# Free-slot semaphores for the two output staging buffers, seeded during the setup blocks of the attention and MLP phases

A Trainium2 kernel in raw Bass, reviewed for correctness before it was run.

## The reference

~~~python
import numpy as np
import jax
import jax.numpy as jnp
def _softmax(x, axis=-1):
    return jax.nn.softmax(x, axis=axis)
def _gelu(x):
    return jax.nn.gelu(x, approximate=True)
def _silu(x):
    return jax.nn.silu(x)
def _sigmoid(x):
    return jax.nn.sigmoid(x)
def _layernorm(x, axis=-1, eps=1e-05):
    m = jnp.mean(x, axis=axis, keepdims=True)
    v = jnp.var(x, axis=axis, keepdims=True)
    return (x - m) / jnp.sqrt(v + eps)
def _scatter_add(tgt, idx, src, axis=0):
    return tgt.at[idx].add(src)
def _segment_sum(src, seg, n):
    return jax.ops.segment_sum(src, seg, n)
kernel_name = 'mk_metaformer_d1_conv_nchw384_r2_16ce35'
def setup_inputs(seed: int=0):
    np.random.seed(seed)
    _w = jnp.asarray
    def _rec_inputs():
        import jax
        import jax.numpy as jnp
        _gk = jax.random.key(seed)
        x = -0.0001538 + 1 * jax.random.normal(jax.random.fold_in(_gk, 1), (16, 192, 32, 32), jnp.float32)
        return x
    x = _rec_inputs()
    def _L0_conv_setup():
        import jax, jax.numpy as jnp
        import numpy as np
        NUM_HEADS = 8
        EPS = 1e-12
        def _l2norm(t):
            n = jnp.sqrt(jnp.sum(t * t, axis=-1, keepdims=True))
            return t / jnp.maximum(n, EPS)
        key = jax.random.key(seed)
        ks = jax.random.split(key, 4)
        B, C, H, W = (16, 192, 32, 32)
        x = jax.random.normal(ks[0], (B, C, H, W), dtype=jnp.float32)
        temperature = jnp.ones((NUM_HEADS, 1, 1), dtype=jnp.float32)
        qkv_w = jax.random.normal(ks[1], (3 * C, C), dtype=jnp.float32) * (1.0 / np.sqrt(C))
        qkv_b = jnp.zeros((3 * C,), dtype=jnp.float32)
        proj_w = jax.random.normal(ks[2], (C, C), dtype=jnp.float32) * (1.0 / np.sqrt(C))
        proj_b = jnp.zeros((C,), dtype=jnp.float32)
        return {'x': x, 'temperature': temperature, 'qkv_w': qkv_w, 'qkv_b': qkv_b, 'proj_w': proj_w, 'proj_b': proj_b}
    _L0_conv_all = _L0_conv_setup()
    _L0_conv_in = {k: v for k, v in _L0_conv_all.items() if k in ('temperature', 'qkv_w', 'qkv_b', 'proj_w', 'proj_b')}
    del _L0_conv_all
    def _L0_ffn_setup():
        import jax, jax.numpy as jnp
        import numpy as np
        NUM_EXPERTS = 4
        TOP_K = 2
        DIM = 192
        HID = 4 * DIM
        key = jax.random.key(seed)
        ks = jax.random.split(key, 5)
        B, S = (16, 1024)
        scale_in = 1.0 / np.sqrt(DIM)
        scale_hid = 1.0 / np.sqrt(HID)
        return {'x': jax.random.normal(ks[0], (B, S, DIM), dtype=jnp.float32), 'gate_w': jax.random.normal(ks[1], (DIM, NUM_EXPERTS), dtype=jnp.float32) * scale_in, 'gate_b': jnp.zeros((NUM_EXPERTS,), dtype=jnp.float32), 'w1': jax.random.normal(ks[2], (NUM_EXPERTS, DIM, HID), dtype=jnp.float32) * scale_in, 'b1': jnp.zeros((NUM_EXPERTS, HID), dtype=jnp.float32), 'w2': jax.random.normal(ks[3], (NUM_EXPERTS, HID, DIM), dtype=jnp.float32) * scale_hid, 'b2': jnp.zeros((NUM_EXPERTS, DIM), dtype=jnp.float32)}
    _L0_ffn_all = _L0_ffn_setup()
    _L0_ffn_in = {k: v for k, v in _L0_ffn_all.items() if k in ('gate_w', 'gate_b', 'w1', 'b1', 'w2', 'b2')}
    del _L0_ffn_all
    return {'x': x, 'L0_conv_temperature': _L0_conv_in['temperature'], 'L0_conv_qkv_w': _L0_conv_in['qkv_w'], 'L0_conv_qkv_b': _L0_conv_in['qkv_b'], 'L0_conv_proj_w': _L0_conv_in['proj_w'], 'L0_conv_proj_b': _L0_conv_in['proj_b'], 'L0_ffn_gate_w': _L0_ffn_in['gate_w'], 'L0_ffn_gate_b': _L0_ffn_in['gate_b'], 'L0_ffn_w1': _L0_ffn_in['w1'], 'L0_ffn_b1': _L0_ffn_in['b1'], 'L0_ffn_w2': _L0_ffn_in['w2'], 'L0_ffn_b2': _L0_ffn_in['b2']}
def reference(x, L0_conv_temperature, L0_conv_qkv_w, L0_conv_qkv_b, L0_conv_proj_w, L0_conv_proj_b, L0_ffn_gate_w, L0_ffn_gate_b, L0_ffn_w1, L0_ffn_b1, L0_ffn_w2, L0_ffn_b2):
    import jax
    import jax.numpy as jnp
    def _L0_conv_ref(x, temperature, qkv_w, qkv_b, proj_w, proj_b):
        import jax, jax.numpy as jnp
        import numpy as np
        NUM_HEADS = 8
        EPS = 1e-12
        def _l2norm(t):
            n = jnp.sqrt(jnp.sum(t * t, axis=-1, keepdims=True))
            return t / jnp.maximum(n, EPS)
        B, C, H, W = x.shape
        nH = NUM_HEADS
        hd = C // nH
        N = H * W
        x_flat = x.reshape(B, C, N).transpose(0, 2, 1)
        qkv = x_flat @ qkv_w.T + qkv_b
        qkv = qkv.reshape(B, N, 3, nH, hd).transpose(2, 0, 3, 1, 4)
        q, k, v = (qkv[0], qkv[1], qkv[2])
        q = _l2norm(q)
        k = _l2norm(k)
        attn = jnp.einsum('bhnd,bhmd->bhnm', q, k) * temperature
        attn = jax.nn.softmax(attn, axis=-1)
        out = jnp.einsum('bhnm,bhmd->bhnd', attn, v)
        out = out.transpose(0, 2, 1, 3).reshape(B, N, C)
        out = out @ proj_w.T + proj_b
        return out.transpose(0, 2, 1).reshape(B, C, H, W)
    def _L0_ffn_ref(x, gate_w, gate_b, w1, b1, w2, b2):
        import jax, jax.numpy as jnp
        import numpy as np
        NUM_EXPERTS = 4
        TOP_K = 2
        DIM = 192
        HID = 4 * DIM
        scores = jnp.einsum('bsd,de->bse', x, gate_w) + gate_b
        probs = jax.nn.softmax(scores, axis=-1)
        topk_vals, topk_idx = jax.lax.top_k(probs, TOP_K)
        mask = jnp.sum(jax.nn.one_hot(topk_idx, NUM_EXPERTS, dtype=probs.dtype), axis=-2)
        masked = probs * mask
        masked = masked / (jnp.sum(masked, axis=-1, keepdims=True) + 1e-09)
        h = jax.nn.gelu(jnp.einsum('bsd,edh->ebsh', x, w1) + b1[:, None, None, :], approximate=False)
        y = jnp.einsum('ebsh,ehd->ebsd', h, w2) + b2[:, None, None, :]
        out = jnp.einsum('bse,ebsd->bsd', masked, y)
        return out
    def _gn(v, G=32, eps=1e-05):
        B_, C_, H_, W_ = v.shape
        g = v.reshape(B_, G, C_ // G, H_, W_)
        m = jnp.mean(g, axis=(2, 3, 4), keepdims=True)
        s = jnp.var(g, axis=(2, 3, 4), keepdims=True)
        return ((g - m) / jnp.sqrt(s + eps)).reshape(v.shape)
    def _ln_c(v, eps=1e-06):
        m = jnp.mean(v, axis=1, keepdims=True)
        s = jnp.var(v, axis=1, keepdims=True)
        return (v - m) / jnp.sqrt(s + eps)
    def _ln_t(v, eps=1e-05):
        m = jnp.mean(v, axis=-1, keepdims=True)
        s = jnp.var(v, axis=-1, keepdims=True)
        return (v - m) / jnp.sqrt(s + eps)
    def _to_tokens(v):
        B_, C_, H_, W_ = v.shape
        return v.reshape(B_, C_, H_ * W_).transpose(0, 2, 1)
    def _from_tokens(t, like):
        B_, C_, H_, W_ = like.shape
        return t.transpose(0, 2, 1).reshape(B_, C_, H_, W_)
    x = x + _L0_conv_ref(_ln_c(x), L0_conv_temperature, L0_conv_qkv_w, L0_conv_qkv_b, L0_conv_proj_w, L0_conv_proj_b)
    t = _to_tokens(x)
    t = t + _L0_ffn_ref(_ln_t(t), L0_ffn_gate_w, L0_ffn_gate_b, L0_ffn_w1, L0_ffn_b1, L0_ffn_w2, L0_ffn_b2)
    x = _from_tokens(t, x)
    return x
_drawn_inputs = setup_inputs
def setup_inputs(seed=0):
    import zlib
    import numpy as np
    out = dict(_drawn_inputs(seed))
    spreads = {'L0_conv_temperature': (1.0, 0.2),
     'L0_conv_qkv_b': (0.0, 0.1),
     'L0_conv_proj_b': (0.0, 0.1),
     'L0_ffn_gate_b': (0.0, 0.1),
     'L0_ffn_b1': (0.0, 0.1),
     'L0_ffn_b2': (0.0, 0.1)}
    factors = {}
    for name, (base, spread) in spreads.items():
        noise = np.random.default_rng([zlib.crc32(name.encode()), seed]).standard_normal(out[name].shape)
        drawn = base * np.exp(spread * noise) if base else spread * noise
        out[name] = jnp.asarray(drawn.astype(out[name].dtype))
    for name, factor in factors.items():
        out[name] = (out[name] * factor).astype(out[name].dtype)
    return out
~~~

## The kernel before

This version passed the check below.

Parts that the change does not touch are left out, as marked.

~~~python
from contextlib import ExitStack
import concourse.bass as bass
from concourse import mybir
F32 = mybir.dt.float32
F16 = mybir.dt.float16
I32 = mybir.dt.int32
ALU = mybir.AluOpType
ACT = mybir.ActivationFunctionType
AX = mybir.AxisListType
B, C, NTOK = 16, 192, 1024
NH, HD = 8, 24
P = 128
HC = C // 2
NT = NTOK // P
HALF = 512
QKV = 3 * C
QCOLS = QKV // 2
NE, HID = 4, 4 * C
NK = HID // P
WSCALE = 64.0
EXP_RANGE = 60.0
KROWS = 4 * HD + 1
GH = NH // 2
UNITS = NH * NT
PRING = 8
QRING = 4
LN1_EPS, LN2_EPS, NORM_EPS = 1e-6, 1e-5, 1e-12
MAGIC = 1597463007.0
PRODUCTS = [(0, 0, P), (1, 1, P), (2, 2, P), (0, 3, P), (1, 4, 64)]
# ... lines 30 to 74 left out
JOBS = unit_jobs()
NPRE = sum(k not in "abc" for js in JOBS.values() for k, _ in js)
NPOST = sum(k in "abc" for js in JOBS.values() for k, _ in js)
PRE_STEPS = 103
POST_STEPS = 8
def job_base(img):
    if isinstance(img, int) and img <= 0:
        return NPRE * (img + 1)
    if isinstance(img, int) and img == B:
        return job_base(B - 1) + NPOST
    return 2 * NPRE + (NPRE + NPOST) * (img - 1)
def has_pre(img):
    return not isinstance(img, int) or img + 1 < B
def has_post(img):
    return not isinstance(img, int) or img >= 1
def jobs_at(img, u):
    return [(k, t) for k, t in JOBS.get(u, []) if (has_post(img) if k in "abc" else has_pre(img))]
# ... lines 92 to 99 left out
def attention_phase(nc, ctx, x, temp, qkv_w, qkv_b, proj_w, proj_b, x1_tokens):
    def sb(name, shape, dt=F32):
        return ctx.enter_context(nc.sbuf_tensor(name, shape, dt))
    def sem(name):
        return ctx.enter_context(nc.semaphore(name))
    x_img = x.rearrange("b (k c) h w -> b c k (h w)", k=2)
    x1_img = x1_tokens.rearrange("(b t p) c -> b p t c", p=P, t=NT)
    ident = sb("ident", [P, P])
    ident16 = sb("ident16", [P, P], F16)
# ... lines 109 to 123 left out
    xn_split = sb("xn_split", [P, 2, 2 * C], F16)
    xn_t = sb("xn_t", [P, 2, 3, P], F16)
    qk = sb("qk", [P, NT, 2 * NH, HD])
    qk_sq = sb("qk_sq", [P, 2 * NH, HD])
    sumsq = sb("sumsq", [P, NT, 2 * NH])
    inv_norm = sb("inv_norm", [P, NT, 2 * NH])
    tmp128 = sb("tmp128", [P, NT * 2 * NH])
    qk_split = sb("qk_split", [P, QRING, 2 * NH, 4, HD], F16)
    v_aug = sb("v_aug", [P, 2, NT, NH, 32])
    stacks = sb("stacks", [KROWS, 2, 2, NH, NTOK], F16)
    probs = sb("probs", [P, PRING, NTOK])
    o_sb = sb("o_sb", [P, 2, 2, NTOK])
    o_norm = sb("o_norm", [P, 2, C])
    o_rec = sb("o_rec", [P, NH])
    o_t = sb("o_t", [HC, 2, 2, P])
    x1 = sb("x1", [P, NT, C])
    flat = probs[:, :, :].rearrange("p r n -> p (r n)")
    w_src = flat[0:HC, 0:6 * 2 * C].rearrange("p (j c) -> p j c", j=6)
    p_src = flat[0:HC, 2304:2304 + 2 * C].rearrange("p (j c) -> p j c", j=2)
    w_f32 = flat[:, 3072:3072 + 3 * QKV].rearrange("p (s n) -> p s n", s=3)
    ps_s = ctx.enter_context(nc.psum_tensor("ps_s", [P, 2, 2, HALF], F32))
    ps_o = ctx.enter_context(nc.psum_tensor("ps_o", [P, 2, HALF], F32))
    ps_m = ctx.enter_context(nc.psum_tensor("ps_m", [P, 2, HALF], F32))
    s_const = sem("s_const")
    s_zero = sem("s_zero")
    s_wload = sem("s_wload")
    s_bload = sem("s_bload")
    s_wt = sem("s_wt")
    s_wt_free = sem("s_wt_free")
    s_setup = sem("s_setup")
    with nc.Block() as block:
        @block.sync
        def _(sp):
            wv = qkv_w.rearrange("(j r) c -> r j c", r=HC)
            sp.dma_start(w_src[:, :, 0:C], wv).then_inc(s_wload, 16)
            sp.dma_start(w_src[:, :, C:2 * C], wv).then_inc(s_wload, 16)
            sp.dma_start(p_src, proj_w.rearrange("(j r) c -> r j c", r=HC)).then_inc(s_wload, 16)
            sp.dma_start(bias_qkv[:, :], qkv_b.rearrange("(a n) -> a n", a=1).to_broadcast([P, QKV])).then_inc(s_bload, 16)
            sp.dma_start(bias_proj[:, :], proj_b.rearrange("(a n) -> a n", a=1).to_broadcast([P, C])).then_inc(s_bload, 16)
            sp.dma_start(temps[:, :], temp.rearrange("h a b -> (a b) h").to_broadcast([P, NH])).then_inc(s_bload, 16)
        @block.gpsimd
        def _(pool):
            pool.memset(ident[:, :], 0.0).then_inc(s_zero, 1)
            pool.memset(ident16[:, :], 0.0).then_inc(s_zero, 1)
            pool.wait_ge(s_zero, 2)
            for m in (ident, ident16):
                pool.affine_select(out=m[:, :], in_=m[:, :], compare_op=ALU.not_equal, fill=1.0, base=0,
                                   pattern=[[-1, P]], channel_multiplier=1).then_inc(s_const, 1)
            own = Steps(pool, s_const, 2)
            own.now(pool.memset(v_aug[:, :, :, :, HD:HD + 1], 1.0))
            own.now(pool.memset(v_aug[:, :, :, :, HD + 1:32], 0.0))
            for par in range(2):
                own.now(pool.memset(stacks[KROWS - 1:KROWS, par, 0, :, :], 1.0))
        @block.tensor
        def _(pe):
            pe.wait_ge(s_const, 1)
            pe.wait_ge(s_wload, 48)
            n = 0
            for s, lo in ((0, 0), (1, P), (2, 64)):
                for j in range(6):
                    if n >= 2:
                        pe.wait_ge(s_wt_free, n - 1)
                    pe.transpose(ps_m[:, n % 2, 0:HC], w_src[:, j, lo:lo + P], ident[0:HC, 0:HC]).then_inc(s_wt, 1)
                    n += 1
            for k in range(2):
                for j in range(2):
                    pe.wait_ge(s_wt_free, n - 1)
                    pe.transpose(ps_m[0:HC, n % 2, 0:HC], p_src[:, j, k * HC:(k + 1) * HC],
                                 ident[0:HC, 0:HC]).then_inc(s_wt, 1)
                    n += 1
        @block.vector
        def _(dve):
            st = Steps(dve, s_setup)
            n = 0
            for s in range(3):
                for j in range(6):
                    dve.wait_ge(s_wt, n + 1)
                    dve.tensor_scalar(w_f32[:, s, j * HC:(j + 1) * HC], ps_m[:, n % 2, 0:HC], WSCALE, None,
                                      ALU.mult).then_inc(s_wt_free, 1)
# ... lines 203 to 207 left out
                                    ps_m[0:HC, n % 2, 0:HC]).then_inc(s_wt_free, 1)
                    n += 1
            dve.wait_ge(s_wt_free, n)
            st.now(dve.tensor_copy(w_qkv[:, 0:3, :], w_f32))
            st.now(dve.tensor_tensor(w_qkv[:, 3, :], w_f32[:, 0, :], w_qkv[:, 0, :], ALU.subtract))
            st.now(dve.tensor_tensor(w_qkv[0:64, 4, :], w_f32[0:64, 1, :], w_qkv[0:64, 1, :], ALU.subtract))
            dve.wait_ge(s_bload, 48)
            st.now(dve.tensor_scalar(shift[:, 0, :], temps[:, :], -1.0, None, ALU.mult))
            st.now(dve.tensor_tensor(shift[:, 1, :], shift[:, 0, :], temps[:, :], ALU.max))
            st.now(dve.tensor_scalar(shift[:, 0, :], shift[:, 1, :], -EXP_RANGE, 0.0, ALU.add, ALU.max))
            st.now(dve.tensor_scalar(shift[:, 1, :], shift[:, 0, :], -1.0, None, ALU.mult))
            for par in range(2):
                st.now(dve.tensor_copy(stacks[KROWS - 1:KROWS, par, 1, :, :],
                                       shift[KROWS - 1:KROWS, 1, :].unsqueeze(2).to_broadcast([1, NH, NTOK])))
    s_x = sem("s_x")
    s_job = sem("s_job")
    s_job_done = sem("s_job_done")
    s_xn = sem("s_xn")
    s_qk = sem("s_qk")
    s_scores = sem("s_scores")
    s_probs = sem("s_probs")
    s_pv = sem("s_pv")
    s_o = sem("s_o")
    s_pre = sem("s_pre")
    s_post = sem("s_post")
    s_x1_out = sem("s_x1_out")
    def sp_image(sp, img):
        if not isinstance(img, int) or img + 2 < B:
            sp.wait_ge(s_job, job_base(img) + job_index(img, ("x", NT - 1)) + 1)
            nxt = img + 2 if isinstance(img, int) else (img + 2) % B
            sp.dma_start(x_in[:, :, :], x_img[nxt]).then_inc(s_x, 16)
        if has_post(img):
            sp.wait_ge(s_job_done, job_base(img) + job_index(img, ("c", NT - 1)) + 1)
            sp.dma_start(x1_img[img - 1], x1[:, :, :]).then_inc(s_x1_out, 16)
    def scores(pe, img, par, u):
        g, m, j = u // (UNITS // 2), u % (UNITS // 2) // GH, u % GH
        h = g * GH + j
        if u == 0:
            pe.wait_ge(s_job_done, job_base(img))
        if not (isinstance(img, int) and UNITS * img + u < 2):
            pe.wait_ge(s_probs, UNITS * img + (u - 1))
        for f in range(2):
            mm = pe.matmul(ps_s[:, u % 2, f, :], stacks[:, par, 1, h, m * P:(m + 1) * P],
                           stacks[:, par, 0, h, f * HALF:(f + 1) * HALF], start=True, stop=True)
        mm.then_inc(s_scores, 1)
    def pv(pe, img, par, k):
        p, f = k // 2, k % 2
        g, m = p // (UNITS // 4), p % (UNITS // 4) // 2
        if f == 0:
            pe.wait_ge(s_probs, UNITS * img + 2 * p + 2)
        if p % (UNITS // 4) == 0 and not (isinstance(img, int) and img == 0 and g == 0):
            pe.wait_ge(s_o, 4 * img + 2 * g + f - 1)
        for u in (2 * p, 2 * p + 1):
            j = u % GH
            mm = pe.matmul(ps_o[32 * j:32 * j + 32, f, :], v_aug[:, par, m, g * GH + j, :],
                           probs[:, u % PRING, f * HALF:(f + 1) * HALF], start=(m == 0), stop=(m == NT - 1))
        mm.then_inc(s_pv, 1)
    def products(pe, out, slot, cols):
        for i, (c, w, rows) in enumerate(PRODUCTS):
            mm = pe.matmul(out, xn_t[0:rows, slot, c, :], w_qkv[0:rows, w, cols], start=(i == 0), stop=(i == 4))
        return mm
    def pe_job(pe, img, par, base, n, job):
        kind, t = job
        bank = ps_m[:, n % 2, :]
        if not (isinstance(img, int) and img == -1 and n < 2):
            pe.wait_ge(s_job_done, base + n - 1)
        tile = slice(t * P, (t + 1) * P)
# ... lines 275 to 324 left out
    def act_image(act, img):
        for u in range(UNITS):
            act.wait_ge(s_scores, UNITS * img + u + 1)
            if not (isinstance(img, int) and UNITS * img + u < PRING):
                act.wait_ge(s_pv, UNITS * img + 2 * ((u - PRING) // 2) + 2)
            act.activation(probs[:, u % PRING, :], ps_s[:, u % 2, :, :].rearrange("p f n -> p (f n)"),
# ... lines 331 to 334 left out
    def dve_job(dve, img, par, base, n, job, pre, post):
        kind, t = job
        bank = ps_m[:, n % 2, :]
        dve.wait_ge(s_job, base + n + 1)
        if not (isinstance(img, int) and img == -1 and n == 0):
            dve.wait_ge(s_job_done, base + n)
        nxt = 1 - par
# ... lines 342 to 348 left out
                split_rows(dve, img, t + 2, pre)
        elif kind == "u":
            dve.scalar_tensor_tensor(qk[:, t, :, :].rearrange("p h d -> p (h d)")[:, 0:QCOLS], bank[:, 0:QCOLS],
                                     1.0 / WSCALE, bias_qkv[:, 0:QCOLS], ALU.mult, ALU.add).then_inc(s_job_done, 1)
        elif kind == "v":
            dve.scalar_tensor_tensor(v_aug[:, nxt, t, :, 0:HD], bank[:, HC:HC + C].rearrange("p (h d) -> p h d", d=HD),
                                     1.0 / WSCALE, bias_qkv[:, 2 * C:QKV].rearrange("p (h d) -> p h d", d=HD),
                                     ALU.mult, ALU.add)
            dve.scalar_tensor_tensor(qk[:, t, :, :].rearrange("p h d -> p (h d)")[:, QCOLS:2 * C], bank[:, 0:HC],
                                     1.0 / WSCALE, bias_qkv[:, QCOLS:2 * C], ALU.mult, ALU.add).then_inc(s_job_done, 1)
            dve.wait_ge(s_job_done, base + n + 1)
            pre.now(dve.tensor_tensor(qk_sq[:, :, :], qk[:, t, :, :], qk[:, t, :, :], ALU.mult))
            pre.now(dve.tensor_reduce(sumsq[:, t, :], qk_sq[:, :, :], AX.X, ALU.add))
        elif kind in "qk":
            dve.tensor_copy(stacks[0:4 * HD, nxt, "qk".index(kind), :, t * P:(t + 1) * P],
                            bank.bitcast(F16)[0:4 * HD, :].rearrange("p (h n) -> p h n", h=NH)).then_inc(s_job_done, 1)
        elif kind == "a":
            o = bank[:, 0:2 * P].rearrange("p (h d) -> p h d", d=32)
            post.now(dve.reciprocal(o_rec[:, :], o[:, :, HD]))
            dve.tensor_tensor(o_norm[:, t % 2, :].rearrange("p (h d) -> p h d", d=HD), o[:, :, 0:HD],
                              o_rec[:, :].unsqueeze(2).to_broadcast([P, NH, HD]), ALU.mult).then_inc(s_job_done, 1)
        elif kind == "b":
            dve.tensor_copy(o_t[:, t % 2, :, :].rearrange("p k n -> p (k n)"),
                            bank[0:HC, 0:2 * P]).then_inc(s_job_done, 1)
        else:
            if t == 0 and not (isinstance(img, int) and img == 1):
                dve.wait_ge(s_x1_out, 16 * (img - 1))
            dve.tensor_tensor(x1[:, t, :], bank[:, 0:C], x_res[:, nxt, t, :], ALU.add).then_inc(s_job_done, 1)
            if has_pre(img):
                dve.wait_ge(s_job_done, base + n + 1)
                residual(dve, nxt, t, pre)
    def residual(dve, nxt, t, pre):
        pre.now(dve.tensor_tensor(x_res[:, nxt, t, :], x_tok[:, t, :], bias_proj[:, :], ALU.add))
    def split_rows(dve, img, t, pre):
        if t > 0:
            dve.wait_ge(s_xn, NT * (img + 1) + t)
        pre.now(dve.tensor_scalar(xn[:, :], x_tok[:, t, :], mean[:, t:t + 1], rstd[:, t:t + 1],
                                  ALU.subtract, ALU.mult))
        pre.now(dve.tensor_copy(xn_split[:, t % 2, 0:C], xn[:, :]))
        dve.tensor_tensor(xn_split[:, t % 2, C:2 * C], xn[:, :], xn_split[:, t % 2, 0:C],
                          ALU.subtract).then_inc(s_xn, 1)
    def split_heads(dve, img, t, pre):
        s = t % QRING
        pre.now(dve.tensor_tensor(qk[:, t, :, :], qk[:, t, :, :],
                                  inv_norm[:, t, :].unsqueeze(2).to_broadcast([P, 2 * NH, HD]), ALU.mult))
        q, k = qk[:, t, 0:NH, :], qk[:, t, NH:2 * NH, :]
        q2 = q.unsqueeze(2).to_broadcast([P, NH, 2, HD])
        k2 = k.unsqueeze(2).to_broadcast([P, NH, 2, HD])
        qs, ks = qk_split[:, s, 0:NH, :, :], qk_split[:, s, NH:2 * NH, :, :]
        pre.mark(dve.tensor_copy(qs[:, :, 0:4:2, :], q2))
        pre.now(dve.tensor_copy(ks[:, :, 0:2, :], k2))
        pre.mark(dve.tensor_tensor(qs[:, :, 1:4:2, :], q2, qs[:, :, 0:4:2, :], ALU.subtract))
# ... lines 401 to 412 left out
    def dve_image(dve, img, par, attend=True):
        base, n = job_base(img), 0
        pre = Steps(dve, s_pre, PRE_STEPS * (img + 1))
        post = Steps(dve, s_post, POST_STEPS * (img - 1))
        if has_pre(img) and not (isinstance(img, int) and img == -1):
            dve.wait_ge(s_xn, NT * (img + 1))
            dve.wait_ge(s_qk, NT * (img + 1))
        for u in range(UNITS):
# ... lines 421 to 427 left out
            if has_pre(img):
# ... lines 429 to 431 left out
                        split_rows(dve, img, t, pre)
                if u == 36:
                    norms_qk(dve, pre)
                if 37 <= u < 37 + QRING:
                    split_heads(dve, img, u - 37, pre)
                if u >= 44 and (u - 44) % 2 == 0 and (u - 44) // 2 + QRING < NT:
                    split_heads(dve, img, (u - 44) // 2 + QRING, pre)
        if has_pre(img) and not has_post(img):
            for t in range(NT):
                residual(dve, 1 - par, t, pre)
        if has_post(img):
            assert post.n == POST_STEPS, post.n
        if has_pre(img):
            assert pre.n == PRE_STEPS, pre.n
    with nc.Block() as block:
        @block.sync
        def _(sp):
            sp.dma_start(x_in[:, :, :], x_img[0]).then_inc(s_x, 16)
            sp_image(sp, -1)
            sp_image(sp, 0)
            with sp.Fori(0, B // 2 - 1) as i:
                for k in range(2):
                    sp_image(sp, i * 2 + 1 + k)
            sp_image(sp, B - 1)
            sp_image(sp, B)
            sp.wait_ge(s_x1_out, 16 * B)
        @block.tensor
        def _(pe):
            pe_image(pe, -1, 1, attend=False)
            pe_image(pe, 0, 0)
            with pe.Fori(0, B // 2 - 1) as i:
                for k in range(2):
                    pe_image(pe, i * 2 + 1 + k, 1 - k)
            pe_image(pe, B - 1, 1)
            pe_image(pe, B, 0, attend=False)
        @block.scalar
        def _(act):
            act_image(act, 0)
            with act.Fori(0, B // 2 - 1) as i:
                for k in range(2):
                    act_image(act, i * 2 + 1 + k)
            act_image(act, B - 1)
        @block.vector
        def _(dve):
            dve_image(dve, -1, 1, attend=False)
            dve_image(dve, 0, 0)
            with dve.Fori(0, B // 2 - 1) as i:
                for k in range(2):
                    dve_image(dve, i * 2 + 1 + k, 1 - k)
            dve_image(dve, B - 1, 1)
            dve_image(dve, B, 0, attend=False)
BT = 4
BTOK = BT * P
NBLK = B * NTOK // BTOK
STEPS = NE * NK
LAG = 2
HBUF, HSPLIT = 3, 4
MLP_PRE_STEPS = 58
SPLIT_STEPS = 7
F_AT, N_AT, G_AT = 4, 10, 14
EXP_AT, GATE_AT = 16, 17
def mlp_jobs_at(blk, n):
    post = not isinstance(blk, int) or blk >= 1
    pre = not isinstance(blk, int) or blk + 1 < NBLK
    jobs = []
    if post and F_AT <= n < F_AT + BT:
# ... lines 498 to 503 left out
def mlp_job_base(blk):
    if isinstance(blk, int) and blk <= 0:
        return (BT + 1) * (blk + 1)
    if isinstance(blk, int) and blk == NBLK:
        return mlp_job_base(blk - 1) + BT
    return 2 * (BT + 1) + (2 * BT + 1) * (blk - 1)
def mlp_phase(nc, ctx, x1_tokens, gate_w, gate_b, w1, b1, w2, b2, out):
    def sb(name, shape, dt=F32):
        return ctx.enter_context(nc.sbuf_tensor(name, shape, dt))
    def sem(name):
        return ctx.enter_context(nc.semaphore(name))
# ... lines 515 to 535 left out
    xn = sb("m_xn", [P, BT, C])
    xn_split = sb("m_xn_split", [P, BT, 2 * C], F16)
    xn_t = sb("m_xn_t", [P, 2, 3, BTOK], F16)
    h_f32 = sb("h_f32", [P, HBUF, BTOK])
    h_split = sb("h_split", [P, HSPLIT, 2, BTOK], F16)
    acc = sb("acc", [P, 2, BT, C])
    logits = sb("logits", [P, BT, NE])
    top = sb("top", [P, BT])
    expo = sb("expo", [P, BT, NE])
    prob = sb("prob", [P, BT, NE])
    beats = sb("beats", [P, BT, NE, NE])
    ties = sb("ties", [P, BT, NE, NE])
    rank = sb("rank", [P, BT, NE])
    total = sb("total", [P, BT])
    gates = sb("gates", [P, 2, BT, NE])
    gates_w = sb("gates_w", [P, 2, BT, NE])
    y_out = sb("y_out", [HC, 2, BTOK])
    ps_h = ctx.enter_context(nc.psum_tensor("ps_h", [P, HBUF, BTOK], F32))
    ps_y = ctx.enter_context(nc.psum_tensor("ps_y", [P, 2, 2, 512], F32))
    ps_j = ctx.enter_context(nc.psum_tensor("ps_j", [P, 512], F32))
    s_zero, s_const = sem("m_zero"), sem("m_const")
    s_wl = [sem(f"m_w1_load{e}") for e in range(2)]
    s_bl = sem("m_b_load")
    s_b1 = sem("m_b1")
    s_setup = sem("m_setup")
    with nc.Block() as block:
        @block.sync
        def _(sp):
            for e in range(NE):
                if e >= 2:
                    sp.wait_ge(s_setup, SPLIT_STEPS * (e - 1))
                for s, (lo, hi, at) in enumerate(((0, P, 0), (P, C, 0), (64, C, 0))):
                    sp.dma_start(stage1[at:at + hi - lo, e % 2, s, :], w1[e, lo:hi, :]).then_inc(s_wl[e % 2], 16)
                sp.dma_start(stage1[64:P, e % 2, 1, :], w1[e, 0:64, :]).then_inc(s_wl[e % 2], 16)
                sp.dma_start(stage2[:, e % 2, :, :], w2[e].rearrange("(k p) c -> p k c", p=P)).then_inc(s_wl[e % 2], 16)
        @block.scalar
        def _(act):
            for s, (lo, hi) in enumerate(((0, P), (P, C), (64, C))):
                act.dma_start(stage_g[0:hi - lo, s, :], gate_w[lo:hi, :]).then_inc(s_bl, 16)
            act.dma_start(stage_g[64:P, 1, :], gate_w[0:64, :]).then_inc(s_bl, 16)
            act.dma_start(stage_b[:, :], b1.rearrange("e (k p) -> (e k) p", p=P)).then_inc(s_bl, 16)
            act.dma_start(bias2[:, :, :], b2.rearrange("(a e) c -> a e c", a=1).to_broadcast([P, NE, C])).then_inc(s_bl, 16)
            act.dma_start(bias_g[:, :], gate_b.rearrange("(a e) -> a e", a=1).to_broadcast([P, NE])).then_inc(s_bl, 16)
        @block.gpsimd
        def _(pool):
            pool.memset(ident[:, :], 0.0).then_inc(s_zero, 1)
            pool.memset(ident16[:, :], 0.0).then_inc(s_zero, 1)
            pool.memset(lower[:, :, :], 0.0).then_inc(s_zero, 1)
            pool.wait_ge(s_zero, 3)
            for m in (ident, ident16):
                pool.affine_select(out=m[:, :], in_=m[:, :], compare_op=ALU.not_equal, fill=1.0, base=0,
                                   pattern=[[-1, P]], channel_multiplier=1).then_inc(s_const, 1)
            own = Steps(pool, s_const, 2)
            for i in range(1, NE):
                own.now(pool.memset(lower[:, i, 0:i], 1.0))
        @block.tensor
        def _(pe):
            pe.wait_ge(s_const, 1)
            pe.wait_ge(s_bl, 16 * 7)
            pe.transpose(ps_j[:, 0:NE * NK], stage_b[:, :], ident[0:NE * NK, 0:NE * NK]).then_inc(s_b1, 1)
        @block.vector
        def _(dve):
            st = Steps(dve, s_setup)
            def split(src, parts, lows):
                st.now(dve.tensor_scalar(src, src, WSCALE, None, ALU.mult))
                st.now(dve.tensor_copy(parts, src))
                for a, hi, lo in lows:
                    st.mark(dve.tensor_tensor(lo, a, hi, ALU.subtract))
                st.wait(st.n)
            for e in range(NE):
                dve.wait_ge(s_wl[e % 2], 80 * (e // 2 + 1))
                a = stage1[:, e % 2, :, :]
                split(a, w1_sb[:, e, 0:3, :], [(a[:, 0, :], w1_sb[:, e, 0, :], w1_sb[:, e, 3, :]),
                                               (a[0:64, 1, :], w1_sb[0:64, e, 1, :], w1_sb[0:64, e, 4, :])])
                a = stage2[:, e % 2, :, :]
                split(a, w2_sb[:, e, 0, :, :], [(a, w2_sb[:, e, 0, :, :], w2_sb[:, e, 1, :, :])])
            dve.wait_ge(s_bl, 16 * 7)
            a = stage_g[:, :, :]
            split(a, wg_sb[:, 0:3, :], [(a[:, 0, :], wg_sb[:, 0, :], wg_sb[:, 3, :]),
                                        (a[0:64, 1, :], wg_sb[0:64, 1, :], wg_sb[0:64, 4, :])])
            dve.wait_ge(s_b1, 1)
            dve.tensor_copy(bias1[:, :], ps_j[:, 0:NE * NK])
    s_x1 = sem("m_x1")
    s_job = sem("m_job")
    s_job_done = sem("m_job_done")
    s_xn = sem("m_xn")
    s_w1 = sem("m_h")
    s_gelu = sem("m_gelu")
    s_h = sem("m_hsplit")
    s_w2 = sem("m_y")
    s_acc = sem("m_acc")
    s_logit = sem("m_logit")
    s_exp = sem("m_exp")
    s_acc0 = sem("m_acc0")
    s_out = sem("m_out")
    s_pre = sem("m_pre")
    s_own = sem("m_own")
    def first(blk):
        return isinstance(blk, int) and blk == -1
    def sp_block(sp, blk, img, half):
        if not isinstance(blk, int) or blk >= 1:
            sp.wait_ge(s_job_done, mlp_job_base(blk) + BT)
            sp.dma_start(out_img[img][:, :, half * BTOK:(half + 1) * BTOK], y_out[:, :, :]).then_inc(s_out, 16)
        if not isinstance(blk, int) or blk + 2 < NBLK:
            nxt = blk + 2 if isinstance(blk, int) else (blk + 2) % NBLK
            sp.wait_ge(s_acc0, blk + 2)
            sp.dma_start(x1_in[:, :, :], x1_blk[nxt]).then_inc(s_x1, 16)
    def first_product(pe, blk, par, n):
        e, k = n // NK, n % NK
        if n == 0:
            pe.wait_ge(s_job_done, mlp_job_base(blk))
        if not (isinstance(blk, int) and STEPS * blk + n < HBUF):
            pe.wait_ge(s_gelu, STEPS * blk + n - HBUF + 1)
        for i, (c, w, rows) in enumerate(PRODUCTS):
            mm = pe.matmul(ps_h[:, n % HBUF, :], w1_sb[0:rows, e, w, k * P:(k + 1) * P], xn_t[0:rows, par, c, :],
                           start=(i == 0), stop=(i == 4))
        mm.then_inc(s_w1, 1)
    def second_product(pe, blk, n):
        e, k = n // NK, n % NK
        pe.wait_ge(s_h, STEPS * blk + n + 1)
        if k == 0 and not (isinstance(blk, int) and NE * blk + e < 2):
            pe.wait_ge(s_acc, NE * blk + e - 1)
        for t in range(BT):
# ... lines 659 to 665 left out
    def pe_mlp_job(pe, blk, par, base, j, job):
        kind, t = job
        if not (first(blk) and j == 0):
            pe.wait_ge(s_job_done, base + j)
        if kind == "f":
# ... lines 671 to 686 left out
    def pe_block(pe, blk, par, main=True):
        base, j = mlp_job_base(blk), 0
        for n in range(STEPS):
            if main:
                first_product(pe, blk, par, n)
            if n >= LAG and main:
                second_product(pe, blk, n - LAG)
            elif n < LAG and (not isinstance(blk, int) or blk >= 1):
                second_product(pe, blk - 1, STEPS - LAG + n)
            for job in mlp_jobs_at(blk, n):
                pe_mlp_job(pe, blk, par, base, j, job)
                j += 1
    def act_block(act, blk, main=True):
        for n in range(STEPS):
            if main:
                act.wait_ge(s_w1, STEPS * blk + n + 1)
                if not (isinstance(blk, int) and STEPS * blk + n < HBUF):
                    act.wait_ge(s_h, STEPS * blk + n - HBUF + 1)
                act.activation(h_f32[:, n % HBUF, :], ps_h[:, n % HBUF, :], ACT.Gelu, bias=bias1[:, n:n + 1],
                               scale=1.0 / WSCALE).then_inc(s_gelu, 1)
            if n == EXP_AT and (not isinstance(blk, int) or blk + 1 < NBLK):
                act.wait_ge(s_logit, blk + 2)
                act.activation(expo[:, :, :], logits[:, :, :], ACT.Exp).then_inc(s_exp, 1)
    def split_hidden(dve, blk, n, own):
        dve.wait_ge(s_gelu, STEPS * blk + n + 1)
        if not (isinstance(blk, int) and STEPS * blk + n < HSPLIT):
            dve.wait_ge(s_w2, STEPS * blk + n - HSPLIT + 1)
        own.now(dve.tensor_copy(h_split[:, n % HSPLIT, 0, :], h_f32[:, n % HBUF, :]))
        dve.tensor_tensor(h_split[:, n % HSPLIT, 1, :], h_f32[:, n % HBUF, :], h_split[:, n % HSPLIT, 0, :],
                          ALU.subtract).then_inc(s_h, 1)
    def add_expert(dve, blk, par, e, own):
        dve.wait_ge(s_w2, STEPS * blk + (e + 1) * NK)
        for t in range(BT):
            ins = dve.scalar_tensor_tensor(acc[:, par, t, :], ps_y[:, e % 2, t // 2, (t % 2) * C:(t % 2 + 1) * C],
                                           gates_w[:, par, t, e:e + 1], acc[:, par, t, :], ALU.mult, ALU.add)
            if t < BT - 1:
                own.mark(ins)
        ins.then_inc(s_acc, 1)
        dve.wait_ge(s_acc, NE * blk + e + 1)
    def mlp_dve_job(dve, blk, par, base, j, job, pre):
        kind, t = job
        dve.wait_ge(s_job, base + j + 1)
        if not (first(blk) and j == 0):
            dve.wait_ge(s_job_done, base + j)
        if kind == "f":
            if t == 0 and not (isinstance(blk, int) and blk == 1):
                dve.wait_ge(s_out, 16 * (blk - 1))
            dve.tensor_copy(y_out[:, :, t * P:(t + 1) * P],
                            ps_j[0:HC, 0:2 * P].rearrange("p (k n) -> p k n", k=2)).then_inc(s_job_done, 1)
        elif kind == "n":
            dve.tensor_copy(xn_t[:, 1 - par, :, t * P:(t + 1) * P],
                            ps_j[:, :].bitcast(F16)[:, 0:3 * P].rearrange("p (k n) -> p k n", k=3)).then_inc(s_job_done, 1)
        else:
            dve.scalar_tensor_tensor(logits[:, :, :], ps_j[:, 0:BT * NE].rearrange("p (t e) -> p t e", e=NE),
                                     1.0 / WSCALE, bias_g[:, :].unsqueeze(1).to_broadcast([P, BT, NE]),
                                     ALU.mult, ALU.add).then_inc(s_job_done, 1)
            dve.wait_ge(s_job_done, base + j + 1)
            pre.now(dve.tensor_reduce(top[:, :], logits[:, :, :], AX.X, ALU.max))
            dve.tensor_tensor(logits[:, :, :], logits[:, :, :], top[:, :].unsqueeze(2).to_broadcast([P, BT, NE]),
                              ALU.subtract).then_inc(s_logit, 1)
    def gate_weights(dve, blk, nxt, pre):
        dve.wait_ge(s_exp, blk + 2)
        dve.wait_ge(s_logit, blk + 2)
        bc = lambda v: v.unsqueeze(2).to_broadcast([P, BT, NE])
        pre.now(dve.tensor_reduce(total[:, :], expo[:, :, :], AX.X, ALU.add))
        pre.now(dve.reciprocal(total[:, :], total[:, :]))
        pre.now(dve.tensor_tensor(prob[:, :, :], expo[:, :, :], bc(total[:, :]), ALU.mult))
        p_i = prob[:, :, :].unsqueeze(3).to_broadcast([P, BT, NE, NE])
        p_j = prob[:, :, :].unsqueeze(2).to_broadcast([P, BT, NE, NE])
        pre.mark(dve.tensor_tensor(beats[:, :, :, :], p_j, p_i, ALU.is_gt))
        pre.now(dve.tensor_tensor(ties[:, :, :, :], p_j, p_i, ALU.is_equal))
        pre.now(dve.tensor_tensor(ties[:, :, :, :], ties[:, :, :, :],
# ... lines 759 to 779 left out
    def dve_block(dve, blk, par, main=True):
        base, j = mlp_job_base(blk), 0
        has_pre = not isinstance(blk, int) or blk + 1 < NBLK
        has_post = not isinstance(blk, int) or blk >= 1
        nxt = 1 - par
        pre = Steps(dve, s_pre, MLP_PRE_STEPS * (blk + 1))
# ... lines 786 to 788 left out
        for n in range(STEPS):
# ... lines 790 to 795 left out
            if has_pre:
# ... lines 797 to 805 left out
                if n == 6:
                    if not first(blk):
                        dve.wait_ge(s_xn, blk + 1)
                    for t in range(BT):
# ... lines 810 to 813 left out
                    pre.now(dve.tensor_copy(xn_split[:, :, 0:C], xn[:, :, :]))
                if n == 9:
                    dve.tensor_tensor(xn_split[:, :, C:2 * C], xn[:, :, :], xn_split[:, :, 0:C],
                                      ALU.subtract).then_inc(s_xn, 1)
            for job in mlp_jobs_at(blk, n):
                mlp_dve_job(dve, blk, par, base, j, job, pre)
                j += 1
            if has_pre:
                if n == GATE_AT:
                    gate_weights(dve, blk, nxt, pre)
                if n in (18, 19, 21, 22):
                    start_acc(dve, blk, nxt, (18, 19, 21, 22).index(n), pre)
        if has_pre:
            assert pre.n == MLP_PRE_STEPS, pre.n
    with nc.Block() as block:
        @block.sync
        def _(sp):
            sp.dma_start(x1_in[:, :, :], x1_blk[0]).then_inc(s_x1, 16)
            sp_block(sp, -1, 0, 0)
            sp_block(sp, 0, 0, 0)
            with sp.Fori(0, NBLK // 2 - 1) as i:
                for k in range(2):
                    sp_block(sp, i * 2 + 1 + k, i, k)
            sp_block(sp, NBLK - 1, B - 1, 0)
            sp_block(sp, NBLK, B - 1, 1)
            sp.wait_ge(s_out, 16 * NBLK)
        @block.tensor
        def _(pe):
            pe_block(pe, -1, 1, main=False)
            pe_block(pe, 0, 0)
            with pe.Fori(0, NBLK // 2 - 1) as i:
                for k in range(2):
                    pe_block(pe, i * 2 + 1 + k, 1 - k)
            pe_block(pe, NBLK - 1, 1)
            pe_block(pe, NBLK, 0, main=False)
        @block.scalar
        def _(act):
            act_block(act, -1, main=False)
            act_block(act, 0)
            with act.Fori(0, NBLK // 2 - 1) as i:
                for k in range(2):
                    act_block(act, i * 2 + 1 + k)
            act_block(act, NBLK - 1)
        @block.vector
        def _(dve):
            dve_block(dve, -1, 1, main=False)
            dve_block(dve, 0, 0)
            with dve.Fori(0, NBLK // 2 - 1) as i:
                for k in range(2):
                    dve_block(dve, i * 2 + 1 + k, 1 - k)
            dve_block(dve, NBLK - 1, 1)
            dve_block(dve, NBLK, 0, main=False)
_INS = ['x', 'L0_conv_temperature', 'L0_conv_qkv_w', 'L0_conv_qkv_b', 'L0_conv_proj_w', 'L0_conv_proj_b',
        'L0_ffn_gate_w', 'L0_ffn_gate_b', 'L0_ffn_w1', 'L0_ffn_b1', 'L0_ffn_w2', 'L0_ffn_b2']
_OUTS = [((B, C, 32, 32), 'float32')]
def metaformer_block(nc, x, temp, qkv_w, qkv_b, proj_w, proj_b, gate_w, gate_b, w1, b1, w2, b2, out, x1_tokens=None):
    if x1_tokens is None:
        x1_tokens = nc.dram_tensor("x1_tokens", [B * NTOK, C], F32, kind="Internal").ap()
# ... lines 872 to 875 left out
def kernel(**inputs):
# ... lines 877 to 881 left out
    for name in _INS:
        a = _np.ascontiguousarray(inputs[name])
        arrays[f"in_{name}_dram"] = a
        args.append(nc.dram_tensor(f"in_{name}_dram", a.shape, mybir.dt.from_np(a.dtype), kind="ExternalInput").ap())
    for i, (shape, dtype) in enumerate(_OUTS):
        dt = mybir.dt.from_np(_np.dtype(dtype))
        args.append(nc.dram_tensor(f"out_{i}_dram", shape, dt, kind="ExternalOutput").ap())
# ... lines 889 to 892 left out
~~~

## The change

The change makes the staging buffers `x1` and `y_out` start out "free", so the first reuse wait needs no special case. A small Pool memset in each setup block adds 16 to the buffer's semaphore, the same amount that one output DMA adds. Every trip can then wait for 16 times its own index, and the closing Sync wait counts one unit more than the number of stores.

~~~diff
--- before.py
+++ after.py
@@ -145,8 +145,9 @@
     ps_o = ctx.enter_context(nc.psum_tensor("ps_o", [P, 2, HALF], F32))
     ps_m = ctx.enter_context(nc.psum_tensor("ps_m", [P, 2, HALF], F32))
     s_const = sem("s_const")
     s_zero = sem("s_zero")
+    s_x1_free = sem("s_x1_free")
     s_wload = sem("s_wload")
     s_bload = sem("s_bload")
     s_wt = sem("s_wt")
     s_wt_free = sem("s_wt_free")
@@ -173,8 +174,9 @@
             own.now(pool.memset(v_aug[:, :, :, :, HD:HD + 1], 1.0))
             own.now(pool.memset(v_aug[:, :, :, :, HD + 1:32], 0.0))
             for par in range(2):
                 own.now(pool.memset(stacks[KROWS - 1:KROWS, par, 0, :, :], 1.0))
+            pool.memset(x1[:, 0, 0:1], 0.0).then_inc(s_x1_free, 16)
         @block.tensor
         def _(pe):
             pe.wait_ge(s_const, 1)
             pe.wait_ge(s_wload, 48)
@@ -229,17 +231,16 @@
     s_pv = sem("s_pv")
     s_o = sem("s_o")
     s_pre = sem("s_pre")
     s_post = sem("s_post")
-    s_x1_out = sem("s_x1_out")
     def sp_image(sp, img):
         if not isinstance(img, int) or img + 2 < B:
             sp.wait_ge(s_job, job_base(img) + job_index(img, ("x", NT - 1)) + 1)
             nxt = img + 2 if isinstance(img, int) else (img + 2) % B
             sp.dma_start(x_in[:, :, :], x_img[nxt]).then_inc(s_x, 16)
         if has_post(img):
             sp.wait_ge(s_job_done, job_base(img) + job_index(img, ("c", NT - 1)) + 1)
-            sp.dma_start(x1_img[img - 1], x1[:, :, :]).then_inc(s_x1_out, 16)
+            sp.dma_start(x1_img[img - 1], x1[:, :, :]).then_inc(s_x1_free, 16)
     def scores(pe, img, par, u):
         g, m, j = u // (UNITS // 2), u % (UNITS // 2) // GH, u % GH
         h = g * GH + j
         if u == 0:
@@ -370,10 +371,10 @@
         elif kind == "b":
             dve.tensor_copy(o_t[:, t % 2, :, :].rearrange("p k n -> p (k n)"),
                             bank[0:HC, 0:2 * P]).then_inc(s_job_done, 1)
         else:
-            if t == 0 and not (isinstance(img, int) and img == 1):
-                dve.wait_ge(s_x1_out, 16 * (img - 1))
+            if t == 0:
+                dve.wait_ge(s_x1_free, 16 * img)
             dve.tensor_tensor(x1[:, t, :], bank[:, 0:C], x_res[:, nxt, t, :], ALU.add).then_inc(s_job_done, 1)
             if has_pre(img):
                 dve.wait_ge(s_job_done, base + n + 1)
                 residual(dve, nxt, t, pre)
@@ -453,9 +454,9 @@
                 for k in range(2):
                     sp_image(sp, i * 2 + 1 + k)
             sp_image(sp, B - 1)
             sp_image(sp, B)
-            sp.wait_ge(s_x1_out, 16 * B)
+            sp.wait_ge(s_x1_free, 16 * (B + 1))
         @block.tensor
         def _(pe):
             pe_image(pe, -1, 1, attend=False)
             pe_image(pe, 0, 0)
@@ -557,8 +558,9 @@
     s_wl = [sem(f"m_w1_load{e}") for e in range(2)]
     s_bl = sem("m_b_load")
     s_b1 = sem("m_b1")
     s_setup = sem("m_setup")
+    s_out = sem("m_out")
     with nc.Block() as block:
         @block.sync
         def _(sp):
             for e in range(NE):
@@ -587,8 +589,9 @@
                                    pattern=[[-1, P]], channel_multiplier=1).then_inc(s_const, 1)
             own = Steps(pool, s_const, 2)
             for i in range(1, NE):
                 own.now(pool.memset(lower[:, i, 0:i], 1.0))
+            pool.memset(y_out[:, 0, 0:1], 0.0).then_inc(s_out, 16)
         @block.tensor
         def _(pe):
             pe.wait_ge(s_const, 1)
             pe.wait_ge(s_bl, 16 * 7)
@@ -626,9 +629,8 @@
     s_acc = sem("m_acc")
     s_logit = sem("m_logit")
     s_exp = sem("m_exp")
     s_acc0 = sem("m_acc0")
-    s_out = sem("m_out")
     s_pre = sem("m_pre")
     s_own = sem("m_own")
     def first(blk):
         return isinstance(blk, int) and blk == -1
@@ -728,10 +730,10 @@
         dve.wait_ge(s_job, base + j + 1)
         if not (first(blk) and j == 0):
             dve.wait_ge(s_job_done, base + j)
         if kind == "f":
-            if t == 0 and not (isinstance(blk, int) and blk == 1):
-                dve.wait_ge(s_out, 16 * (blk - 1))
+            if t == 0:
+                dve.wait_ge(s_out, 16 * blk)
             dve.tensor_copy(y_out[:, :, t * P:(t + 1) * P],
                             ps_j[0:HC, 0:2 * P].rearrange("p (k n) -> p k n", k=2)).then_inc(s_job_done, 1)
         elif kind == "n":
             dve.tensor_copy(xn_t[:, 1 - par, :, t * P:(t + 1) * P],
@@ -835,9 +837,9 @@
                 for k in range(2):
                     sp_block(sp, i * 2 + 1 + k, i, k)
             sp_block(sp, NBLK - 1, B - 1, 0)
             sp_block(sp, NBLK, B - 1, 1)
-            sp.wait_ge(s_out, 16 * NBLK)
+            sp.wait_ge(s_out, 16 * (NBLK + 1))
         @block.tensor
         def _(pe):
             pe_block(pe, -1, 1, main=False)
             pe_block(pe, 0, 0)
~~~

## The check

The check is the build for the chip, then a run in the instruction-level simulator with its race detector on. The run must end, and the outputs must be finite and agree with the reference within bounds. The ways it can end:

A. it passes
B. a data race: two accesses to the same memory (SBUF, PSUM or DRAM) that nothing orders, a PSUM bank conflict among them
C. a semaphore race: a wait that different increments can meet, or an increment or clear that is not ordered with a wait and can change what the wait sees
D. deadlock or hang: instructions wait on each other for ever, whether the build finds the cycle, the simulator stops, or the run times out
E. NaN or inf turns up in an output or on the way
F. wrong values: finite, but they differ from the reference by more than the check allows
G. a read of memory that was never written or still holds another tile's data, or an access out of bounds
H. the build refuses the kernel: no space, an operand or instruction that the hardware rules do not allow, or a check of the builder such as low-precision accumulation
I. the chip stops the program with an error

## The review, before the run

**`s_x1_free`, counts.** The seed is `pool.memset(x1[:, 0, 0:1], 0.0).then_inc(s_x1_free, 16)`. Stores run for img 1 to 16 and add 16 each.
- The wait is now `dve.wait_ge(s_x1_free, 16 * img)`, reached once per image at job `("c", 0)`.
- At img=1 it needs 16, which is the seed alone.
- At img=2 it needs 32, which is the seed plus the store of image 0.
- At img=16 it needs 256, which is the seed plus 15 stores, issued at img 1 to 15.
- The closing wait `16 * (B + 1)` is 272 = 16 + 16·16.
- The loop covers img 1 to 14. `16 * img` is as valid on the loop expression as the old `16 * (img - 1)`.

**`s_out`, counts.** NBLK = 32.
- At blk=1 the wait needs 16, the seed.
- At blk=32 it needs 512 = 16 + 31·16, with stores issued at blk 1 to 31.
- The closing wait is 16·33 = 528, the exact total.
- No wait exceeds what can arrive, and none is a unit low.

**Can a wait be met by the wrong increment?** The store of trip `img` is issued after `sp.wait_ge(s_job_done, ... ("c", NT - 1)) + 1)`. DVE reaches that increment only after passing its own `16 * img` wait at `("c", 0)`. So store `img` cannot contribute to wait `img`, and two stores are never in flight on one semaphore. That matters because partial DMA increments could otherwise mix. The Pool seed precedes the first store through the img=1 wait itself. The same chain holds for `s_out` through `mlp_job_base(blk) + BT`.

**`x1` and `y_out`, data order.** The seed memsets are the last Pool instructions of their blocks, and Pool does not wait on them. Each carries the increment that DVE requires before its first write of the buffer, so the write-after-write is ordered even if the block end does not drain Pool. No DMA reads either buffer before DVE has filled it. The zero written to column 0 is overwritten before the first store.

**Aliasing.** `x1` is its own tensor; the setup overlays `w_src`, `p_src` and `w_f32` lie in `probs`. If the MLP phase reuses attention SBUF, `y_out` is now written earlier than before. By rough sizes it falls over the old `stacks`. Their last reads precede the final attention store, which Sync awaits before the block ends. Pool already wrote `ident` and `lower` at this point in the passing version, so that block boundary already orders Pool.

**Names and lifetime.** `s_x1_free` and `s_out` are declared before their setup blocks and live in the phase's `ctx`. No use of `s_x1_out` remains in the shown lines. The semaphore count is unchanged.

**Shapes and rules.** `x1[:, 0, 0:1]` is 128×1 and `y_out[:, 0, 0:1]` is 96×1, both fp32 in SBUF. Pool may write them; PSUM is not involved. Numerics do not change.

**Least trust.** A compute instruction adds 16 to a semaphore that DMAs also count on. The Trainium skill's "Trainium Kernel Development and Optimization" gives compute increments as 1 and DMA increments as 16. "DMA: Bandwidth & Descriptors" in the same skill advises one dedicated semaphore that is 0 at first DMA use. Here it is 16 at first use and is fed by both Pool and DMA. A builder that enforces either rule would refuse the kernel (H), and a detector that demands a single kind of producer would report C. The arithmetic does not break: the seed is a whole unit of 16, it is fully delivered before the first DMA, and every wait stays a multiple of 16. No shown line or stated tool check refuses a compute increment of 16.

**Chances.** A 66, B 3, C 9, D 4, E 1, F 1, G 1, H 13, I 2.

Forecast: A

## The result

The version passed the check.

## Which parts matter

Each of these was run through the same check:

- the change without its part at lines 177 to 233 (from `@block.tensor`) of the kernel before: deadlocked ("DeadlockException: Deadlock detected! / simulate(): machine quiescent with 7 timeline(s) still parked — deadlock: /   core 0 I-12194: parked on SemWait { wait: SyncWait { sync_type: semaphore, id: 110, ant_name: Some("s_job_done"), wait_mode: sem_ge_reg, wait_value: None, wait_reg: Some("SP_tmp_231") }, receive_overhead_ns: 0 }")
- the change without its part at lines 732 to 839 (from `if t == 0 and not (isinstance(blk, int) and blk == 1):`) of the kernel before: failed with a data race ("RaceCondition: Single-core race (core 0) / WRITE(y_out) without proper synchronization with prior op READ(y_out) that updates m_out to 496, but this WRITE only waited on m_out >= 480. The prior op is SDMA packets on HWDGE queue of SP (qSPDynamicHW) engines 0,1,2,3,4,5,6,7,8,9,10,11,12,13,14,15 (#120 on engine 0). / Prior Instruction I-7878 :  SP DMACopy out=[dt.float32@out_0_dram_set:R[SP_tmp_7876][[1024, 96], [98304, 2], [1, 512]], R64[SP_bcreg1_lo:SP_bcreg1_hi]] in=[dt.float32@y_out_set:[[1024, 96], [512, 2], [1, 512]], R64[SP_bcreg1_lo:SP_bcreg1_hi]] ")

## Why

The change moves the zero point of two semaphores by 16. The seed and the waits must move together, and each of the two runs with a part left out takes away one side.

**Seed of `s_x1_free`.** The first part left out holds `pool.memset(x1[:, 0, 0:1], 0.0).then_inc(s_x1_free, 16)` and the removal of `s_x1_out`, which would only be a spare semaphore. Without the seed nothing raises `s_x1_free` before the first store.
- In DVE's code order, the waiter `dve.wait_ge(s_x1_free, 16 * img)` stands at job `("c", 0)` of image 1. It comes before DVE's own `s_job_done` increments for `("c", 0)` to `("c", 7)`.
- In Sync's code order, the holder is the store. It stands after `sp.wait_ge(s_job_done, job_base(img) + job_index(img, ("c", NT - 1)) + 1)`.
- So DVE waits for 16 that only the store can give, and Sync waits for DVE's `("c", 7)`.

The run deadlocked and printed the Sync side: parked on `s_job_done` with `SP_tmp_231`. A register wait fits the loop, whose first trip is image 1. The DVE side is read from the code, since the message printed only one parked wait.

**Waits on `s_out`.** The store of block b leaves the count at 16 + 16·b. The second run kept the seed and put back both MLP waits, so DVE waited for `16 * (blk - 1)`.
- The report names a read that raises `m_out` to 496. Here 496 = 16 + 16·30, so this is the store of block 30, in the loop's last trip with k = 1.
- The write waited on 480 = 16·(31 − 1), so this is block 31, the first one unrolled after the loop.
- The changed line asks for 16·31 = 496, exactly that store's full count. DVE therefore cannot overwrite `y_out` while the store of block 30 still reads it.

**Partial DMA counts.** A wait for the full count is safe only if no later store can help to meet it. Store b is issued after DVE has finished the last `"f"` job of block b, which stands behind DVE's wait for store b − 1. Two stores on one semaphore are never in flight together.

**Seed against first write.** DVE's first wait is for 16, and only the seed can supply it. That orders the memset before DVE's first write of the same column, whether or not the block end does so too.

**Closing waits.** `16 * (B + 1)` is 272 = 16 + 16·16, and `16 * (NBLK + 1)` is 528 = 16 + 32·16. The old totals beside a seed would be one store short. The second run had the old MLP total as well, but reported the `y_out` race.

**Not settled.**
- From block 2 on, every trip of the second run was one unit low by the same arithmetic, yet only the pair of blocks 30 and 31 was printed. Why the earlier ones were not is not shown.
- The mirror cases were not run: old waits on `s_x1_free`, and a missing MLP seed. The code predicts the same two failures.
- A wrong closing wait alone was not run.

## On a chip

The pass shows that the builder, the simulator and the race detector accept a Pool increment of 16 on a semaphore that DMAs then count on; no chip run is shown. The Trainium skill's "DMA: Bandwidth & Descriptors" asks for a dedicated semaphore that is 0 at first DMA use, and here it is 16, so that point stays open, as does the increment of 1 that the review cites for compute instructions.

## The review in hindsight

The forecast was right. The deciding step was counting both sides with the seed included: "At blk=32 it needs 512 = 16 + 31·16, with stores issued at blk 1 to 31". On the same ladder the 496 in the race message is the wait of block 31, one block earlier, and the 480 is one unit below it. The second step was "store `img` cannot contribute to wait `img`". The same order of code lines explains the deadlock once the seed is gone.

The 13 put on H and 9 on C came from the compute increment of 16. The review weighed it as a rule that might be enforced and found no line that did; the pass closes it for the build and the detector.

One step claimed more than the printed lines give: "By rough sizes it falls over the old `stacks`". The declarations before `xn` in the MLP phase, and the lines that open the two phases, are left out. Where `y_out` lies cannot be counted, and whether it shares memory with the attention phase is open. The verdict did not rest on the exact place alone: the review also pointed to the passing version, which already wrote `ident` and `lower` from Pool at that point.

## What to carry to other kernels

When a semaphore gets a starting credit, list every wait on it, the closing one included, and shift each by exactly that credit. The runs show both halves: waits shifted without the credit deadlock (by the code, at the first use), and a credit without shifted waits lets the buffer be overwritten while its store still reads it. Compute the count after store b and the count that the next writer asks for; where nothing else orders that writer after the store, they must be equal. Then check that no later DMA on the same semaphore can help to meet that wait. Whether a semaphore that DMAs count on may start above 0 on a chip is a separate check, which these runs do not make.
